# Rotary-attention transformer layers followed by a routed mixture-of-experts stage

A Trainium2 kernel in raw Bass, and a series of changes to it. Each change is traced through the code, then its result is given.

`layers_program` keeps the residual stream `h_all` in SBUF and runs 128 layer-and-sample items through a software pipeline, where one `slot` works on several items at different stages. PE does the transposes and matmuls into eight PSUM banks, ACT does the exponential, GELU and copies, DVE does norms, row maxima and residual adds, Pool does powers and row adds, and SP issues the loads and the moves into `qstack` and `kstack`. `experts_program` then takes 64 tiles through a norm, a sigmoid router, gated expert products and a down projection, and stores the result. Each engine has its own program, with static slots at both ends and a `Fori` of four slots per trip between them. Counting semaphores order the engines, mostly rising by one per item or step and by 16 per DMA.

## The inputs

The reference program's inputs, by name, type and shape:

~~~text
L0_attn_x: float32 [32, 256, 128]
L0_attn_Wq: float32 [4, 128, 128]
L0_attn_bq: float32 [4, 128]
L0_attn_Wk: float32 [4, 128, 128]
L0_attn_bk: float32 [4, 128]
L0_attn_Wv: float32 [4, 128, 128]
L0_attn_bv: float32 [4, 128]
L0_attn_Wo: float32 [4, 128, 128]
L0_attn_bo: float32 [4, 128]
L0_attn_u_bias: float32 [4, 16, 8]
L0_attn_W1: float32 [4, 512, 128]
L0_attn_b1: float32 [4, 512]
L0_attn_W2: float32 [4, 128, 512]
L0_attn_b2: float32 [4, 128]
L0_attn_ln1_w: float32 [4, 128]
L0_attn_ln1_b: float32 [4, 128]
L0_attn_ln2_w: float32 [4, 128]
L0_attn_ln2_b: float32 [4, 128]
L0_ffn_router_w: float32 [16, 128]
L0_ffn_correction_bias: float32 [16]
L0_ffn_gate_w: float32 [16, 128, 32]
L0_ffn_up_w: float32 [16, 128, 32]
L0_ffn_down_w: float32 [16, 32, 128]
L0_ffn_shared_gate_w: float32 [256, 128]
L0_ffn_shared_up_w: float32 [256, 128]
L0_ffn_shared_down_w: float32 [128, 256]
~~~

## The kernel

This version passes the check below. Parts that the changes do not touch are left out, as marked.

~~~python
from contextlib import ExitStack
import numpy as np
import concourse.bass as bass
from concourse import mybir
F32 = mybir.dt.float32
BF16 = mybir.dt.bfloat16
ALU = mybir.AluOpType
ACT = mybir.ActivationFunctionType
AX_X = mybir.AxisListType.X
B, S, D = 32, 256, 128
H, HD = 16, 8
LAYERS, DI = 4, 512
T = S // 128
N = LAYERS * B
FC = DI // 128
SCALE = HD ** -0.5
PARTS_Q = (0, 0, 0, 1, 1, 2)
PARTS_K = (0, 1, 2, 0, 1, 0)
NB = len(PARTS_Q)
ROT0 = NB * HD
MROW = 2 * NB * HD
STACK = MROW + 2
RING = 4
STEPS = 12
PR = 6
VW = 32
MASK = -1.0e30
STACK_DMAS = 3 * NB
PER = 4
E, G, EH = 16, 4, 32
HS = 256
NT = B * T
GU = E * EH + HS
HIGH, LOW = 3.0e38, -3.0e38
def wait_alone(eng, sem, value, apart):
    if not isinstance(value, int):
        eng.wait_ge(sem, value)
        eng.sem_inc(apart, 1)
    elif value > 0:
        eng.wait_ge(sem, value)
def at_least(eng, sem, value):
    if not isinstance(value, int) or value > 0:
        eng.wait_ge(sem, value)
def capped(value, most):
    return min(value, most) if isinstance(value, int) else value
def bf16_parts(x):
    import ml_dtypes
    parts = []
    for _ in range(3):
        p = x.astype(ml_dtypes.bfloat16)
        parts.append(p)
        x = x - p.astype(np.float64)
    return parts
def position_tables():
    import ml_dtypes
    inv = (1.0 / np.float32(10000.0) ** (np.arange(0, HD, 2, dtype=np.float32) / np.float32(HD))).astype(np.float64)
    angle = np.arange(S, dtype=np.float64)[:, None] * inv[None, :]
    sin, cos = np.sin(angle), np.cos(angle)
    turn = np.zeros((128, 2, T, 2 * 64), np.float32)
    for t in range(T):
        rows = slice(t * 128, t * 128 + 128)
        s64 = np.repeat(sin[rows], H, axis=1)
        c64 = np.repeat(cos[rows], H, axis=1)
        turn[:, 0, t] = np.concatenate([s64, s64], axis=1)
        turn[:, 1, t] = np.concatenate([c64, -c64], axis=1)
    key = np.concatenate([cos, sin], axis=1).T
    parts = bf16_parts(key)
    stack = np.concatenate([parts[p] for p in PARTS_K] + [np.ones((2, S), ml_dtypes.bfloat16)], axis=0)
    q, k = np.arange(128)[:, None], np.arange(128)[None, :]
    mask = np.tile(np.where(k > q, np.float32(MASK), np.float32(0)), (1, 4)).astype(ml_dtypes.bfloat16)
    return {
        "c_turn": turn.reshape(128, -1),
        "c_keys": np.ascontiguousarray(stack),
        "c_mask": np.ascontiguousarray(mask),
        "c_maskT": np.ascontiguousarray(np.tile(mask[:, 0:128].T, (1, 4))),
        "c_eye": np.eye(128, dtype=np.float32),
        "c_eyeb": np.eye(128).astype(ml_dtypes.bfloat16),
    }
def layers_program(nc, a, h_all):
    with ExitStack() as ctx:
        def sb(name, shape, dt=F32):
            return ctx.enter_context(nc.sbuf_tensor(name, shape, dt))
        def sem(name):
            return ctx.enter_context(nc.semaphore(name))
        bank = ctx.enter_context(nc.psum_tensor("bank", [128, 8, 512], F32))
        def bank16(i):
            return bank[:, i, :].bitcast(BF16)
# ... lines 88 to 93 left out
        b_o = sb("b_o", [128, LAYERS, D])
        b_2 = sb("b_2", [128, LAYERS, D])
        ln_cols = sb("ln_cols", [128, LAYERS, 4])
        b_1 = sb("b_1", [128, LAYERS, FC])
        turn = sb("turn", [128, 2, T, D])
        mask = sb("mask", [128, 4, 128], BF16)
        maskT = sb("maskT", [128, 4, 128], BF16)
        eye = sb("eye", [128, 128])
        eyeb = sb("eyeb", [128, 128], BF16)
        expo = sb("expo", [128, 16])
        stats0 = sb("stats0", [128, PER * T, 6])
        mv0 = sb("mv0", [128, PER * T, 2])
        ve0 = sb("ve0", [128, PER * T])
        rstd0 = sb("rstd0", [128, PER * T])
        stats1 = sb("stats1", [128, T, 6])
        mv1 = sb("mv1", [128, T, 2])
# ... lines 110 to 118 left out
        parts = sb("parts", [128, T, 3, 3, D], BF16)
        base = sb("base", [128, 2, 3, 3, S], BF16)
        v_tok = sb("v_tok", [128, RING, T, D])
        v_pad = sb("v_pad", [128, 2, T, H, VW])
        qstack = sb("qstack", [STACK, RING, H, S], BF16)
        kstack = sb("kstack", [STACK, RING, H, S], BF16)
        negmax = sb("negmax", [128, 2, T, H])
        negparts = sb("negparts", [128, T, 2, H], BF16)
        negrows = sb("negrows", [2 * H, S], BF16)
        probs = sb("probs", [128, PR, 512])
        ctxT_raw = sb("ctxT_raw", [128, 4, S])
        rsum = sb("rsum", [128, T, H])
# ... lines 131 to 136 left out
        xn2 = sb("xn2", [128, T, D])
        xn2T = sb("xn2T", [128, S])
        hidden = sb("hidden", [128, FC, S])
        x_landed = sem("x_landed")
        consts_landed = sem("consts_landed")
        keys_landed = sem("keys_landed")
        prefilled = sem("prefilled")
        zeros_filled = sem("zeros_filled")
        apart_dve, apart_pool, apart_sp = (sem(f"apart_{e}") for e in ("dve", "pool", "sp"))
        stats0_done = sem("stats0_done")
        mv0_ready = sem("mv0_ready")
        ve0_ready = sem("ve0_ready")
        rstd0_ready = sem("rstd0_ready")
# ... lines 150 to 172 left out
        neg_split = sem("neg_split")
        neg_turned = sem("neg_turned")
        negrows_ready = sem("negrows_ready")
        negrows_landed = sem("negrows_landed")
        scoresT_done = sem("scoresT_done")
        exp_done = sem("exp_done")
        context_done = sem("context_done")
        context_out = sem("context_out")
        context_turned = sem("context_turned")
        rsum_ready = sem("rsum_ready")
        ctx_ready = sem("ctx_ready")
        ctx_turned = sem("ctx_turned")
        ctxT_ready = sem("ctxT_ready")
        proj_done = sem("proj_done")
        bo_added = sem("bo_added")
        h1_ready = sem("h1_ready")
        stats2_done = sem("stats2_done")
        mv2_ready = sem("mv2_ready")
# ... lines 191 to 200 left out
        x_tiles = a["x"].rearrange("b (t p) d -> p b t d", p=128)
        X_DMAS = B // PER
        def mod(n, m):
            return n % m
        def layer(n):
            return n // B
        CONST_DMAS = 14
        FIRST_LOOP, LAST_LOOP = 2, 31
        LAST_SLOT = N + 5
        def slots(eng, slot):
            for s in range(-1, 4 * FIRST_LOOP):
                slot(s, s % 4)
            with eng.Fori(FIRST_LOOP, LAST_LOOP) as g:
                for u in range(4):
                    slot(4 * g + u, u)
            for s in range(4 * LAST_LOOP, LAST_SLOT):
                slot(s, s % 4)
        def live(n):
            return not isinstance(n, int) or 0 <= n < N
        block = ctx.enter_context(nc.Block())
        @block.sync
        def _(sp):
            sp.dma_start(eye[:], a["c_eye"]).then_inc(consts_landed, 16)
            for c in range(X_DMAS):
                w = B // X_DMAS
                sp.dma_start(h_all[:, c * w:(c + 1) * w], x_tiles[:, c * w:(c + 1) * w]).then_inc(x_landed, 16)
            sp.dma_start(eyeb[:], a["c_eyeb"]).then_inc(consts_landed, 16)
            sp.dma_start(w_qkv[:], a["w_qkv"].rearrange("l p n -> p l n")).then_inc(consts_landed, 16)
            sp.dma_start(ln_cols[:], a["ln_cols"].rearrange("p (l c) -> p l c", l=LAYERS)).then_inc(consts_landed, 16)
            sp.dma_start(b_qkv[:], a["b_qkv"].rearrange("(o l) n -> o l n", o=1).broadcast_to([128, LAYERS, 3 * D])).then_inc(consts_landed, 16)
            sp.dma_start(b_u[:], a["u"].rearrange("(o l) n -> o l n", o=1).broadcast_to([128, LAYERS, D])).then_inc(consts_landed, 16)
            sp.dma_start(turn[:], a["c_turn"].rearrange("p (a t n) -> p a t n", a=2, t=T)).then_inc(consts_landed, 16)
            sp.dma_start(mask[:], a["c_mask"].rearrange("p (a n) -> p a n", a=4)).then_inc(consts_landed, 16)
            sp.dma_start(maskT[:], a["c_maskT"].rearrange("p (a n) -> p a n", a=4)).then_inc(consts_landed, 16)
            for r in range(RING):
                sp.dma_start(kstack[ROT0:STACK, r],
                             a["c_keys"].rearrange("p (o n) -> p o n", o=1).broadcast_to([STACK - ROT0, H, S])
                             ).then_inc(keys_landed, 16)
            sp.dma_start(b_o[:], a["bo"].rearrange("(o l) n -> o l n", o=1).broadcast_to([128, LAYERS, D])).then_inc(consts_landed, 16)
            sp.dma_start(b_2[:], a["b2"].rearrange("(o l) n -> o l n", o=1).broadcast_to([128, LAYERS, D])).then_inc(consts_landed, 16)
            sp.dma_start(w_o[:], a["w_o"].rearrange("l p n -> p l n")).then_inc(consts_landed, 16)
            sp.dma_start(b_1[:], a["b_1"].rearrange("p (l c) -> p l c", l=LAYERS)).then_inc(consts_landed, 16)
            sp.dma_start(w_2[:], a["w_2"].rearrange("l (c p) n -> p l c n", p=128)).then_inc(consts_landed, 16)
            sp.dma_start(w_1[:], a["w_1"][0]).then_inc(w1_landed, 16)
            def slot(s, u):
                n, r = s - 3, (u - 3) % RING
                if live(n):
                    wait_alone(sp, negrows_ready, n + 1, apart_sp)
                    for i in range(2):
                        sp.dma_start(qstack[MROW + i:MROW + i + 1, r], negrows[i * H:(i + 1) * H, :]
                                     ).then_inc(negrows_landed, 16)
                n, r = s - 1, (u - 1) % RING
                if live(n):
                    wait_alone(sp, base_ready, 3 * (n + 1), apart_sp)
                    wait_alone(sp, scoresT_done, STEPS * (n - 3), apart_sp)
                    for c in range(NB):
                        rows = slice(c * HD, (c + 1) * HD)
                        rot_rows = slice(ROT0 + c * HD, ROT0 + (c + 1) * HD)
                        p = r % 2
                        sp.dma_start(qstack[rows, r], base[:, p, PARTS_Q[c], 0]).then_inc(stack_landed[r], 16)
                        sp.dma_start(kstack[rows, r], base[:, p, PARTS_K[c], 1]).then_inc(stack_landed[r], 16)
                        sp.dma_start(qstack[rot_rows, r], base[:, p, PARTS_Q[c], 2]).then_inc(stack_landed[r], 16)
            def next_w1(ly):
                sp.wait_ge(up_done, 2 * B * ly)
                sp.dma_start(w_1[:], a["w_1"][ly]).then_inc(w1_landed, 16)
# ... lines 266 to 284 left out
        def _(pe):
# ... lines 286 to 291 left out
            def f2(n, t):
# ... lines 293 to 296 left out
                pe.matmul(bank[:, b, 0:3 * D], xn1T[:, t * 128:(t + 1) * 128], w_qkv[:, layer(n)],
                          start=True, stop=True).then_inc(qkv_done, 1)
            def f3(n, j):
                b = 5 + j % 2
# ... lines 301 to 311 left out
                for src in range(3):
                    for t in range(T):
                        last = pe.transpose(o[:, src, t], parts[:, t, j, src], eyeb[:])
                last.then_inc(parts_turned, 1)
            def m_bank(n, u, k):
                r = u % RING
                if k == 0:
                    pe.wait_ge(stack_landed[r], 16 * STACK_DMAS * (n // RING + 1))
                at_least(pe, max_done, STEPS * n + k - 1)
                b = k % 2
                if k < 4:
                    pe.matmul(bank[:, b, :], eyeb[:], mask[:], start=True, stop=True)
                    for i in range(4):
                        hd = 4 * k + i
                        last = pe.matmul(bank[:, b, i * 128:(i + 1) * 128], qstack[0:MROW, r, hd, 0:128],
                                         kstack[0:MROW, r, hd, 0:128], start=False, stop=True,
                                         skip_group_check=True)
                else:
                    two = bank[:, b, :].rearrange("p (h k) -> p h k", h=2)
                    pe.matmul(two[:, :, 128:256], eyeb[:], mask[:, 0:2], start=True, stop=True)
                    for i in range(2):
                        hd = 2 * (k - 4) + i
                        last = pe.matmul(two[:, i], qstack[0:MROW, r, hd, 128:256], kstack[0:MROW, r, hd, :],
                                         start=False, stop=True, skip_group_check=True)
                last.then_inc(scores_done, 1)
            def m1(n):
# ... lines 338 to 341 left out
                for t in range(T):
                    last = pe.transpose(bank16(6)[0:2 * H, t * 128:(t + 1) * 128],
                                        negparts[:, t].rearrange("p a h -> p (a h)"), eyeb[:])
                last.then_inc(neg_turned, 1)
            def a_bank(n, u, k):
                r = u % RING
                if k == 0:
                    pe.wait_ge(negrows_landed, 32 * (n + 1))
                at_least(pe, exp_done, STEPS * n + k - 1)
                b = 2 + k % 2
                grp, kind = k // 3, k % 3
                if kind < 2:
                    two = bank[:, b, :].rearrange("p (h q) -> p h q", h=2)
                    pe.matmul(two[:, :, 0:128], eyeb[:], maskT[:, 0:2], start=True, stop=True)
                    for i in range(2):
                        hd = 4 * grp + 2 * kind + i
                        last = pe.matmul(two[:, i], kstack[:, r, hd, 0:128], qstack[:, r, hd, :],
                                         start=False, stop=True, skip_group_check=True)
                else:
                    pe.matmul(bank[:, b, :], eyeb[:], maskT[:], start=True, stop=True)
                    for i in range(4):
                        hd = 4 * grp + i
                        last = pe.matmul(bank[:, b, i * 128:(i + 1) * 128], kstack[:, r, hd, 128:256],
                                         qstack[:, r, hd, 128:256], start=False, stop=True, skip_group_check=True)
                last.then_inc(scoresT_done, 1)
            def pv(n, u, grp):
                pe.wait_ge(exp_done, STEPS * n + 3 * grp + 3)
                if grp == 0:
                    pe.wait_ge(vpad_ready, n + 1)
                if grp % 2 == 0:
                    at_least(pe, context_out, 2 * n + grp // 2)
                v = u % 2
                c0 = (grp % 2) * S
                for i in range(4):
                    hd = 4 * grp + i
                    p0 = probs[:, (3 * grp + i // 2) % PR, (i % 2) * S:(i % 2 + 1) * S]
                    pe.matmul(bank[32 * i:32 * i + VW, 4, c0:c0 + S], v_pad[:, v, 0, hd], p0,
                              start=True, stop=True, skip_group_check=True)
                for i in range(4):
                    hd = 4 * grp + i
                    p1 = probs[:, (3 * grp + 2) % PR, i * 128:(i + 1) * 128]
                    last = pe.matmul(bank[32 * i:32 * i + VW, 4, c0 + 128:c0 + S], v_pad[:, v, 1, hd], p1,
                                     start=False, stop=True, skip_group_check=True)
                last.then_inc(context_done, 1)
            def b1(n, t):
                if t == 0:
                    pe.wait_ge(context_out, 2 * (n + 1))
                    at_least(pe, h2_ready, n)
                else:
                    pe.wait_ge(ctx_ready, 2 * n + 1)
                for grp in range(4):
                    last = pe.transpose(bank[:, 7, grp * 128:(grp + 1) * 128],
                                        ctxT_raw[:, grp, t * 128:(t + 1) * 128], eye[:])
                last.then_inc(context_turned, 1)
            def b2(n):
                pe.wait_ge(ctx_ready, 2 * (n + 1))
                for t in range(T):
                    last = pe.transpose(bank[:, 7, t * 128:(t + 1) * 128], ctx_tok[:, t], eye[:])
                last.then_inc(ctx_turned, 1)
            def b3(n):
# ... lines 402 to 424 left out
            def b6(n):
# ... lines 426 to 430 left out
                last.then_inc(down_done, 1)
            pe.wait_ge(consts_landed, 16 * CONST_DMAS)
            pe.wait_ge(keys_landed, 16 * RING)
            pe.wait_ge(prefilled, 2)
            def slot(s, u):
                for k in range(STEPS):
                    if live(s - 2):
                        m_bank(s - 2, u - 2, k)
                    if k < 4 and live(s - 4):
                        a_bank(s - 4, u - 4, k + 8)
                    if k >= 4 and live(s - 3):
                        a_bank(s - 3, u - 3, k - 4)
                    if k == 9 and live(s - 3):
                        pv(s - 3, u - 3, 0)
                    if k in (0, 3, 6) and live(s - 4):
                        pv(s - 4, u - 4, 1 + k // 3)
                    if k == 0 and live(s):
                        f1(s)
                    if k == 1 and live(s - 3):
                        m1(s - 3)
                    if k in (2, 3) and live(s):
                        f2(s, k - 2)
                    if k == 2 and live(s - 5):
                        b4(s - 5)
                    if k == 3 and live(s - 5):
                        b5(s - 5, 0)
                    if k == 4 and live(s - 5):
                        b5(s - 5, 1)
                    if k == 7 and live(s - 5):
                        b6(s - 5)
                    if k in (8, 9) and live(s - 4):
                        b1(s - 4, k - 8)
                    if k == 10 and live(s - 4):
                        b2(s - 4)
                    if k == 11 and live(s - 4):
                        b3(s - 4)
                    if k in (8, 9, 10) and live(s):
                        f3(s, k - 8)
            slots(pe, slot)
        @block.scalar
        def _(act):
            def exp_bank(n, k):
                act.wait_ge(scoresT_done, STEPS * n + k + 1)
                at_least(act, context_done, 4 * n + (k - PR) // 3 + 1)
                act.activation(probs[:, k % PR], bank[:, 2 + k % 2, :], ACT.Exp, scale=SCALE).then_inc(exp_done, 1)
            def xn1T_out(n):
                act.wait_ge(xn1_turned, n + 1)
# ... lines 478 to 500 left out
            def gelu(n):
                for c in range(FC):
# ... lines 503 to 505 left out
                    act.activation(hidden[:, c], bank[:, 7 - c // 2, (c % 2) * S:(c % 2 + 1) * S], ACT.Gelu,
                                   bias=b_1[:, layer(n), c:c + 1]).then_inc(gelu_done, 1)
            act.wait_ge(consts_landed, 16 * CONST_DMAS)
            def slot(s, u):
                for k in range(STEPS):
                    if k < 4 and live(s - 4):
                        exp_bank(s - 4, k + 8)
                    if k >= 4 and live(s - 3):
                        exp_bank(s - 3, k - 4)
                    if k == 0 and live(s):
                        xn1T_out(s)
                    if k == 1 and live(s - 4):
                        context_copy(s - 4, 0)
                    if k == 7 and live(s - 4):
                        context_copy(s - 4, 1)
                    if k == 2 and live(s - 5):
                        xn2T_out(s - 5)
                    if k == 5 and live(s - 5):
                        gelu(s - 5)
                    if k == 10 and live(s - 4):
                        ctxT_out(s - 4)
                    if k in (8, 9, 10) and live(s):
                        parts_out(s, u, k - 8)
            slots(act, slot)
        @block.vector
        def _(dve):
            dve.memset(expo[:], -0.5).then_inc(prefilled, 1)
            dve.wait_ge(x_landed, 16 * X_DMAS)
            with dve.Fori(0, B // PER) as c:
                for i in range(PER * T):
                    last = dve.bn_stats(stats0[:, i], h_all[:, c * PER + i // T, i % T])
                last.then_inc(stats0_done, 1)
                wait_alone(dve, stats0_done, c + 1, apart_dve)
                for i in range(PER * T):
                    last = dve.bn_aggr(mv0[:, i], stats0[:, i])
                last.then_inc(mv0_ready, 1)
                dve.wait_ge(rstd0_ready, c + 1)
                for i in range(PER * T):
                    tile = h_all[:, c * PER + i // T, i % T]
                    last = dve.tensor_scalar(tile, tile, mv0[:, i, 0:1], rstd0[:, i:i + 1], ALU.subtract, ALU.mult)
                last.then_inc(ln0_done, 1)
            dve.wait_ge(ln0_done, B // PER)
            def norm_stats(stats, mv, stats_sem, mv_sem, n):
                b = mod(n, B)
                for t in range(T):
                    last = dve.bn_stats(stats[:, t], h_all[:, b, t])
                last.then_inc(stats_sem, 1)
                wait_alone(dve, stats_sem, n + 1, apart_dve)
                for t in range(T):
                    last = dve.bn_aggr(mv[:, t], stats[:, t])
                last.then_inc(mv_sem, 1)
            def norm_apply(xn, mv, rstd, rstd_sem, used_sem, xn_sem, n):
                b = mod(n, B)
                dve.wait_ge(rstd_sem, n + 1)
                at_least(dve, used_sem, n)
                for t in range(T):
                    dve.tensor_scalar(xn[:, t], h_all[:, b, t], mv[:, t, 0:1], rstd[:, t:t + 1],
                                      ALU.subtract, ALU.mult).then_inc(xn_sem, 1)
            def stats_1(n):
                norm_stats(stats1, mv1, stats1_done, mv1_ready, n)
            def apply_1(n):
                norm_apply(xn1, mv1, rstd1, rstd1_ready, xn1_turned, xn1_ready, n)
            def stats_2(n):
                wait_alone(dve, h1_ready, n + 1, apart_dve)
                norm_stats(stats2, mv2, stats2_done, mv2_ready, n)
            def apply_2(n):
                norm_apply(xn2, mv2, rstd2, rstd2_ready, xn2_turned, xn2_ready, n)
            def qkv_out(n, u, t):
                dve.wait_ge(qkv_done, 2 * n + t + 1)
                at_least(dve, rot_ready, n)
# ... lines 576 to 593 left out
            def max_bank(n, u, k):
                dve.wait_ge(scores_done, STEPS * n + k + 1)
                p = u % 2
                if k < 4:
                    o, i = negmax[:, p, 0, 4 * k:4 * k + 4], bank[:, k % 2, :].rearrange("p (h c) -> p h c", h=4)
                else:
                    j = 2 * (k - 4)
                    o, i = negmax[:, p, 1, j:j + 2], bank[:, k % 2, :].rearrange("p (h c) -> p h c", h=2)
                dve.tensor_reduce(o, i, AX_X, ALU.max, negate=True).then_inc(max_done, 1)
            def neg_parts(n, u):
                dve.wait_ge(max_done, STEPS * (n + 1))
                at_least(dve, neg_turned, n)
                m = negmax[:, u % 2]
# ... lines 607 to 622 left out
            def resid_1(n):
# ... lines 624 to 626 left out
                h = h_all[:, b].rearrange("p t c -> p (t c)")
                dve.tensor_tensor(h, bank[:, 7, 0:S], h, ALU.add).then_inc(h1_ready, 1)
            def resid_2(n):
                b = mod(n, B)
# ... lines 631 to 633 left out
                dve.tensor_tensor(h, bank[:, 7, 0:S], h, ALU.add).then_inc(h2_ready, 1)
            dve.wait_ge(consts_landed, 16 * CONST_DMAS)
            def slot(s, u):
                if live(s - 3):
                    neg_parts(s - 3, u - 3)
                for k in range(STEPS):
                    if live(s - 2):
                        max_bank(s - 2, u - 2, k)
                    if k == 1 and live(s - 5):
                        apply_2(s - 5)
                    if k == 1 and live(s - 3):
                        negrows_out(s - 3)
                    if k in (2, 3) and live(s):
                        qkv_out(s, u, k - 2)
                    if k == 4 and live(s):
                        split(s, 0, 2, qk_split)
                    if k == 5 and live(s + 1):
                        stats_1(s + 1)
                    if k == 7 and live(s):
                        dve.wait_ge(rot_ready, s + 1)
                        split(s, 2, 3, rot_split)
                    if k == 7 and live(s - 5):
                        resid_2(s - 5)
                    if k in (8, 9) and live(s - 4):
                        divide(s - 4, k - 8)
                    if k == 10 and live(s + 1):
                        apply_1(s + 1)
                    if k == 11 and live(s - 4):
                        resid_1(s - 4)
                        stats_2(s - 4)
            slots(dve, slot)
        @block.gpsimd
        def _(pool):
# ... lines 667 to 670 left out
            with pool.Fori(0, B // PER) as c:
                wait_alone(pool, mv0_ready, c + 1, apart_pool)
                pool.tensor_scalar(ve0[:], mv0[:, :, 1], 1e-5, None, ALU.add).then_inc(ve0_ready, 1)
                pool.wait_ge(ve0_ready, c + 1)
                pool.tensor_tensor(rstd0[:], ve0[:], expo[:, 0:PER * T], ALU.pow).then_inc(rstd0_ready, 1)
            pool.wait_ge(consts_landed, 16 * CONST_DMAS)
            def power(ve, mv, rstd, mv_sem, ve_sem, rstd_sem, n):
                wait_alone(pool, mv_sem, n + 1, apart_pool)
                pool.tensor_scalar(ve[:], mv[:, :, 1], 1e-6, None, ALU.add).then_inc(ve_sem, 1)
                pool.wait_ge(ve_sem, n + 1)
                pool.tensor_tensor(rstd[:], ve[:], expo[:, 0:T], ALU.pow).then_inc(rstd_sem, 1)
            def turned(n):
                pool.wait_ge(qk_ready, 2 * (n + 1))
# ... lines 684 to 694 left out
            def v_padded(n, u):
                pool.wait_ge(v_ready, 2 * (n + 1))
                wait_alone(pool, context_done, 4 * (n - 1), apart_pool)
                pool.tensor_copy(v_pad[:, u % 2, :, :, 0:HD],
                                 v_tok[:, u % RING].rearrange("p t (h w) -> p t h w", w=HD)
                                 ).then_inc(vpad_ready, 1)
            def add_row(n, rows, read_sem, value, added_sem):
                pool.wait_ge(read_sem, value)
                h = h_all[:, mod(n, B)]
                pool.tensor_tensor(h, h, rows[:, layer(n)].unsqueeze(1).broadcast_to([128, T, D]), ALU.add
                                   ).then_inc(added_sem, 1)
            def slot(s, u):
                for k in range(STEPS):
                    if k == 0 and live(s - 5):
                        power(ve2, mv2, rstd2, mv2_ready, ve2_ready, rstd2_ready, s - 5)
                    if k == 2 and live(s - 5):
                        add_row(s - 5, b_2, xn2_ready, 2 * (s - 4), b2_added)
                    if k == 3 and live(s):
                        turned(s)
                    if k == 6 and live(s + 1):
                        power(ve1, mv1, rstd1, mv1_ready, ve1_ready, rstd1_ready, s + 1)
                    if k == 8 and live(s - 2):
                        v_padded(s - 2, u - 2)
                    if k == 9 and live(s - 4):
                        add_row(s - 4, b_o, xn1_ready, 2 * (s - 3), bo_added)
            slots(pool, slot)
def experts_program(nc, a, h_all, out):
    with ExitStack() as ctx:
        def sb(name, shape, dt=F32):
            return ctx.enter_context(nc.sbuf_tensor(name, shape, dt))
        def sem(name):
            return ctx.enter_context(nc.semaphore(name))
        bank = ctx.enter_context(nc.psum_tensor("ebank", [128, 8, 512], F32))
# ... lines 728 to 730 left out
        bias_rows = sb("bias_rows", [128, E])
        eye = sb("eeye", [128, 128])
        expo = sb("eexpo", [128, 1])
        XR = 4
# ... lines 735 to 760 left out
        gated = sb("gated", [128, GU])
        act_all = sb("act_all", [128, 2, GU])
        hw = sb("hw", [128, 2, E * EH])
        hT = sb("hT", [128, GU // 128, 128])
        ot = sb("ot", [128, XR, D])
        weights_landed = sem("weights_landed")
        apart_dve, apart_pool, apart_sp = (sem(f"eapart_{e}") for e in ("dve", "pool", "sp"))
        xin_landed = [sem(f"xin_landed{i}") for i in range(XR)]
        filled = sem("filled")
        x1_ready = sem("x1_ready")
        stats_done = sem("estats_done")
        mv_ready = sem("emv_ready")
        ve_ready = sem("eve_ready")
        rstd_ready = sem("erstd_ready")
# ... lines 775 to 778 left out
        score_ready = sem("score_ready")
        route = sem("route")
        combine_ready = sem("combine_ready")
        in_done = sem("in_done")
# ... lines 783 to 788 left out
        down_done = sem("edown_done")
        out_ready = sem("out_ready")
        out_landed = [sem(f"out_landed{i}") for i in range(XR)]
        h_tiles = h_all[:].rearrange("p b t d -> p (b t) d")
        x_tiles = a["x"].rearrange("b (t p) d -> (b t) p d", p=128)
        out_tiles = out.rearrange("b (t p) d -> (b t) p d", p=128)
        WEIGHT_DMAS = 5
        ROUTE = 17
        FIRST, LAST = 1, 15
        def live(n):
            return not isinstance(n, int) or 0 <= n < NT
        def slots(eng, slot):
            for s in range(-2, 4 * FIRST):
                slot(s, s % 4)
            with eng.Fori(FIRST, LAST) as g:
                for u in range(4):
                    slot(4 * g + u, u)
            for s in range(4 * LAST, NT + 1):
                slot(s, s % 4)
        block = ctx.enter_context(nc.Block())
        @block.sync
        def _(sp):
            sp.dma_start(eye[:], a["c_eye"]).then_inc(weights_landed, 16)
            def load(n, u):
                if live(n):
                    r = u % XR
                    wait_alone(sp, x1_ready, n - XR + 1, apart_sp)
                    sp.dma_start(xin[:, r], x_tiles[n]).then_inc(xin_landed[r], 16)
            load(0, 0)
            load(1, 1)
            sp.dma_start(w_router[:], a["router"]).then_inc(weights_landed, 16)
            sp.dma_start(bias_rows[:], a["correction"].rearrange("(o e) -> o e", o=1).broadcast_to([128, E])
                         ).then_inc(weights_landed, 16)
            sp.dma_start(w_in[:], a["w_in"]).then_inc(weights_landed, 16)
            sp.dma_start(w_down[:], a["w_down"].rearrange("(c p) n -> p c n", p=128)).then_inc(weights_landed, 16)
            def slot(s, u):
                if not (isinstance(s, int) and s < -2):
                    load(s + 4, u + 4)
                if live(s - 1):
                    r = (u - 1) % XR
                    wait_alone(sp, out_ready, s, apart_sp)
                    sp.dma_start(out_tiles[s - 1], ot[:, r]).then_inc(out_landed[r], 16)
            slots(sp, slot)
            for r in range(XR):
                sp.wait_ge(out_landed[r], 16 * (NT // XR))
        @block.tensor
        def _(pe):
            pe.wait_ge(weights_landed, 16 * WEIGHT_DMAS)
            def x_turn(n):
                pe.wait_ge(xn_ready, n + 1)
                at_least(pe, score_ready, n)
                pe.transpose(bank[:, 6, 0:128], xn[:], eye[:]).then_inc(xn_turned, 1)
            def router(n, u):
                pe.wait_ge(xT_ready, n + 1)
                pe.matmul(bank[:, 6, 0:E], xT[:, u % 2], w_router[:], start=True, stop=True
                          ).then_inc(logits_done, 1)
            def product(n, u, i):
                if i == 0:
                    at_least(pe, act_ready, n - 1)
                last = pe.matmul(bank[:, 3 * (u % 2) + i, :], xT[:, u % 2], w_in[:, i * 512:(i + 1) * 512],
                                 start=True, stop=True)
                if i == 2:
                    last.then_inc(in_done, 1)
            def h_turn(n, u, half):
                if half == 0:
                    pe.wait_ge(hw_ready, n + 1)
                    pe.wait_ge(act_ready, n + 1)
                    at_least(pe, out_ready, n)
                else:
                    pe.wait_ge(hT_ready, 2 * n + 1)
                for i in range(3):
                    c = 3 * half + i
                    src = hw[:, u % 2, c * 128:(c + 1) * 128] if c < E * EH // 128 else \
                        act_all[:, u % 2, c * 128:(c + 1) * 128]
                    last = pe.transpose(bank[:, 7, i * 128:(i + 1) * 128], src, eye[:])
                last.then_inc(h_turned, 1)
            def down(n):
                pe.wait_ge(hT_ready, 2 * (n + 1))
                for c in range(GU // 128):
                    last = pe.matmul(bank[:, 7, 0:D], hT[:, c], w_down[:, c], start=(c == 0),
                                     stop=(c == GU // 128 - 1))
                last.then_inc(down_done, 1)
            def slot(s, u):
                if live(s + 1):
                    x_turn(s + 1)
                if live(s - 1):
                    h_turn(s - 1, u - 1, 0)
                if live(s):
                    product(s, u, 0)
                if live(s - 1):
                    h_turn(s - 1, u - 1, 1)
                if live(s + 1):
                    router(s + 1, u + 1)
                if live(s):
                    product(s, u, 1)
                    product(s, u, 2)
                if live(s - 1):
                    down(s - 1)
            slots(pe, slot)
        @block.scalar
        def _(act):
            def slot(s, u):
                n = s + 1
                if live(n):
                    act.wait_ge(xn_turned, n + 1)
                    at_least(act, in_done, n - 1)
                    act.copy(xT[:, (u + 1) % 2], bank[:, 6, 0:128]).then_inc(xT_ready, 1)
                n = s - 1
                if live(n):
                    for half in range(2):
                        act.wait_ge(h_turned, 2 * n + half + 1)
                        if half == 0:
                            at_least(act, down_done, n)
                        act.copy(hT[:, 3 * half:3 * half + 3].rearrange("p c n -> p (c n)"), bank[:, 7, 0:384]
                                 ).then_inc(hT_ready, 1)
                n = s + 1
                if live(n):
                    act.wait_ge(logits_done, n + 1)
                    at_least(act, combine_ready, n - 1)
                    act.activation(score[:, (u + 1) % 2], bank[:, 6, 0:E], ACT.Sigmoid).then_inc(score_ready, 1)
                if live(s):
                    act.wait_ge(in_done, s + 1)
                    at_least(act, gated_ready, s - 1)
                    b = 3 * (u % 2)
                    act.activation(gate_sig[:, u % 2], bank[:, b:b + 3].rearrange("p b c -> p (b c)")[:, 0:GU],
                                   ACT.Sigmoid).then_inc(sig_ready, 1)
            slots(act, slot)
        @block.vector
        def _(dve):
# ... lines 918 to 921 left out
            dve.memset(cand[:, E:E + 4], HIGH)
            dve.memset(crep[:], HIGH).then_inc(filled, 1)
            dve.wait_ge(filled, 1)
            dve.wait_ge(weights_landed, 16 * WEIGHT_DMAS)
            def residual(n, u):
                r = u % XR
                dve.wait_ge(xin_landed[r], 16 * (n // XR + 1))
                dve.tensor_tensor(h_tiles[:, n], xin[:, r], h_tiles[:, n], ALU.add).then_inc(x1_ready, 1)
                wait_alone(dve, x1_ready, n + 1, apart_dve)
                dve.bn_stats(stats[:], h_tiles[:, n]).then_inc(stats_done, 1)
                wait_alone(dve, stats_done, n + 1, apart_dve)
                dve.bn_aggr(mv[:], stats[:]).then_inc(mv_ready, 1)
            def norm(n):
                dve.wait_ge(rstd_ready, n + 1)
                at_least(dve, xn_turned, n)
                dve.tensor_scalar(xn[:], h_tiles[:, n], mv[:, 0:1], rstd[:, 0:1], ALU.subtract, ALU.mult
                                  ).then_inc(xn_ready, 1)
            def routing(n, u):
                sc = score[:, u % 2]
                step = [0]
                def link(ins):
                    step[0] += 1
                    ins.then_inc(route, 1)
                    wait_alone(dve, route, ROUTE * n + step[0], apart_dve)
                dve.wait_ge(score_ready, n + 1)
                link(dve.tensor_tensor(sb16[:], sc, bias_rows[:], ALU.add))
                v = sb16[:].rearrange("p (g a b) -> p g a b", g=G, a=2)
                dve.tensor_tensor(pairs[:, 0], v[:, :, 0], v[:, :, 1], ALU.max)
                link(dve.tensor_tensor(pairs[:, 1], v[:, :, 0], v[:, :, 1], ALU.min))
                dve.tensor_tensor(tops[:, 0], pairs[:, 0, :, 0], pairs[:, 0, :, 1], ALU.max)
# ... lines 952 to 982 left out
            def result(n, u):
                r = u % XR
                dve.wait_ge(down_done, n + 1)
                if not (isinstance(n, int) and n < XR):
                    dve.wait_ge(out_landed[r], 16 * (n // XR))
                dve.tensor_tensor(ot[:, r], bank[:, 7, 0:D], h_tiles[:, n], ALU.add).then_inc(out_ready, 1)
            def slot(s, u):
                if live(s + 2):
                    residual(s + 2, u + 2)
                if live(s + 1):
                    routing(s + 1, u + 1)
                if live(s + 2):
                    norm(s + 2)
                if live(s):
                    gating(s, u)
                if live(s - 1):
                    result(s - 1, u - 1)
            slots(dve, slot)
        @block.gpsimd
        def _(pool):
            pool.wait_ge(filled, 1)
            def slot(s, u):
                n = s + 2
                if live(n):
                    wait_alone(pool, mv_ready, n + 1, apart_pool)
                    pool.tensor_scalar(ve[:], mv[:, 1:2], 1e-5, None, ALU.add).then_inc(ve_ready, 1)
                    pool.wait_ge(ve_ready, n + 1)
                    pool.tensor_tensor(rstd[:], ve[:], expo[:], ALU.pow).then_inc(rstd_ready, 1)
                if live(s):
                    pool.wait_ge(combine_ready, s + 1)
                    pool.wait_ge(act_ready, s + 1)
                    at_least(pool, h_turned, 2 * (s - 1))
                    pool.tensor_tensor(hw[:, u % 2].rearrange("p (e h) -> p e h", e=E),
                                       act_all[:, u % 2, 0:E * EH].rearrange("p (e h) -> p e h", e=E),
                                       combine[:, u % 2].unsqueeze(2).broadcast_to([128, E, EH]), ALU.mult
                                       ).then_inc(hw_ready, 1)
            slots(pool, slot)
def kernel(**inputs):
    import concourse.bacc as bacc
    from concourse.bass_utils import run_bass_kernel_spmd
    def i(name):
        return np.asarray(inputs[name])
    def feature_major(w):
        return w.reshape(LAYERS, H, HD, D).transpose(0, 2, 1, 3).reshape(LAYERS, D, D)
    def feature_major_row(b):
        return b.reshape(LAYERS, H, HD).transpose(0, 2, 1).reshape(LAYERS, D)
# ... lines 1029 to 1054 left out
    a = {name[3:]: nc.dram_tensor(name, x.shape, mybir.dt.from_np(x.dtype), kind="ExternalInput").ap()
         for name, x in arrays.items()}
    out = nc.dram_tensor("out", (B, S, D), F32, kind="ExternalOutput").ap()
    with nc.sbuf_tensor("h_all", [128, B, T, D], F32) as h_all:
# ... lines 1059 to 1063 left out
~~~

## The check

Each version is built for the chip and then run in the instruction-level simulator with its race detector on. The run must end, and the outputs must be finite and agree with the reference within bounds. A version can fail by a data race (a PSUM bank conflict among them), a semaphore race, a deadlock, NaN or inf, wrong values, a read of memory that it has not written, or a refusal by the build. The simulator fills memory that was never written with NaN and refuses most reads of bytes that still belong to an earlier tile.

## Change 1, to the kernel above

~~~diff
--- before.py
+++ after.py
@@ -376,7 +376,7 @@
                     hd = 4 * grp + i
                     p0 = probs[:, (3 * grp + i // 2) % PR, (i % 2) * S:(i % 2 + 1) * S]
                     pe.matmul(bank[32 * i:32 * i + VW, 4, c0:c0 + S], v_pad[:, v, 0, hd], p0,
-                              start=True, stop=True, skip_group_check=True)
+                              start=True, stop=False, skip_group_check=True)
                 for i in range(4):
                     hd = 4 * grp + i
                     p1 = probs[:, (3 * grp + 2) % PR, i * 128:(i + 1) * 128]
@@ -530,12 +530,12 @@
         @block.vector
         def _(dve):
             dve.memset(expo[:], -0.5).then_inc(prefilled, 1)
-            dve.wait_ge(x_landed, 16 * X_DMAS)
             with dve.Fori(0, B // PER) as c:
+                dve.wait_ge(x_landed, 16 * (c + 1))
                 for i in range(PER * T):
                     last = dve.bn_stats(stats0[:, i], h_all[:, c * PER + i // T, i % T])
                 last.then_inc(stats0_done, 1)
-                wait_alone(dve, stats0_done, c + 1, apart_dve)
+                dve.wait_ge(stats0_done, c + 1)
                 for i in range(PER * T):
                     last = dve.bn_aggr(mv0[:, i], stats0[:, i])
                 last.then_inc(mv0_ready, 1)
@@ -550,7 +550,7 @@
                 for t in range(T):
                     last = dve.bn_stats(stats[:, t], h_all[:, b, t])
                 last.then_inc(stats_sem, 1)
-                wait_alone(dve, stats_sem, n + 1, apart_dve)
+                dve.wait_ge(stats_sem, n + 1)
                 for t in range(T):
                     last = dve.bn_aggr(mv[:, t], stats[:, t])
                 last.then_inc(mv_sem, 1)
@@ -566,7 +566,7 @@
             def apply_1(n):
                 norm_apply(xn1, mv1, rstd1, rstd1_ready, xn1_turned, xn1_ready, n)
             def stats_2(n):
-                wait_alone(dve, h1_ready, n + 1, apart_dve)
+                dve.wait_ge(h1_ready, n + 1)
                 norm_stats(stats2, mv2, stats2_done, mv2_ready, n)
             def apply_2(n):
                 norm_apply(xn2, mv2, rstd2, rstd2_ready, xn2_turned, xn2_ready, n)
~~~

The change clears `stop` on the first `pv` matmuls, moves DVE's `x_landed` wait into the chunk loop with a growing count, and replaces three `wait_alone` calls with plain waits. Two things are to be checked: whether `x_landed` at `16 * (c + 1)` guarantees that every `h_all` tile of chunk `c` has landed, and whether the `stats0_done`, `stats_sem` and `h1_ready` waits still hold back their readers.

`X_DMAS = B // PER` is 8. SP issues the eight `h_all` loads back to back, each with `.then_inc(x_landed, 16)`, 128 in all. At `c = 0` DVE passes `dve.wait_ge(x_landed, 16 * (c + 1))` at 16, and `bn_stats` reads `h_all[:, 0]` to `h_all[:, 3]`.

The Trainium skill's page "DMA: Bandwidth & Descriptors" states that a 128-partition DMA runs on 16 engines that each add 1 independently, so a partial count on a semaphore shared by several DMAs in flight identifies none of them. Two engines done with their shares of all eight loads give 2 × 8 = 16, while the other 14 may have landed nothing of chunk 0. Only 128, at `c = 7`, is unambiguous.

`stats0_done`, `stats_sem` and `h1_ready` rise by one per trip or item and are awaited at `c + 1` or `n + 1`; the plain `wait_ge` still precedes each reader on DVE. The `stop=False` in `pv` comes into play only after this loop. The first `x_landed` wait is a semaphore race, on a chip as well.

Verdict: it fails with a semaphore race.

Result: the version failed with a semaphore race.

~~~text
SemaphoreRace: DVE (I-11456) waits for semaphore $100 x_landed >= 16, which can be met by SP (I-53) (incremented it to 16) and also by SP (I-60) (incremented it to 128): on hardware the wait may pass after either.
~~~

## Change 2, to the kernel above

~~~diff
--- before.py
+++ after.py
@@ -324,7 +324,7 @@
                     for i in range(4):
                         hd = 4 * k + i
                         last = pe.matmul(bank[:, b, i * 128:(i + 1) * 128], qstack[0:MROW, r, hd, 0:128],
-                                         kstack[0:MROW, r, hd, 0:128], start=False, stop=True,
+                                         kstack[0:MROW, r, hd, 0:128], start=False, stop=(i == 3),
                                          skip_group_check=True)
                 else:
                     two = bank[:, b, :].rearrange("p (h k) -> p h k", h=2)
~~~

In the `k < 4` branch of `m_bank`, the four per-head matmuls that add onto the mask now set `stop` only on the last one instead of on each. Two things are to be checked: whether all four column ranges of the bank are complete and readable when `max_bank` passes `scores_done`, and whether each `start=False` matmul still accumulates onto the mask values whatever its `stop` flag.

For each `k < 4`, `pe.matmul(bank[:, b, :], eyeb[:], mask[:], start=True, stop=True)` writes all 512 columns. Four matmuls then cover columns 0–127, 128–255, 256–383 and 384–511, and `last.then_inc(scores_done, 1)` sits on the fourth. The Trainium skill's page "PSUM — Partial Sum Buffer" states that matmuls complete in program order, so this one increment covers all five. `max_bank` waits for `STEPS * n + k + 1`, the increment of this `k`. The mask matmul opens and closes its own group, and the four others carry `skip_group_check=True`, so no checked group stands open at the read.

The same page states that a matmul without the first flag adds where the written bit is set, and that the last flag has no observable effect. The mask matmul sets the bits of all 512 columns on all 128 partitions. None of the four has `start=True`, so none clears them, and each adds its product once to the mask in its own 128 columns. The sums are unchanged.

Verdict: it passes the check.

Result: the version passed the check.

## Change 3, to the kernel above

~~~diff
--- before.py
+++ after.py
@@ -764,7 +764,6 @@
         hT = sb("hT", [128, GU // 128, 128])
         ot = sb("ot", [128, XR, D])
         weights_landed = sem("weights_landed")
-        apart_dve, apart_pool, apart_sp = (sem(f"eapart_{e}") for e in ("dve", "pool", "sp"))
         xin_landed = [sem(f"xin_landed{i}") for i in range(XR)]
         filled = sem("filled")
         x1_ready = sem("x1_ready")
@@ -812,7 +811,7 @@
             def load(n, u):
                 if live(n):
                     r = u % XR
-                    wait_alone(sp, x1_ready, n - XR + 1, apart_sp)
+                    wait_alone(sp, x1_ready, n - XR + 1, weights_landed)
                     sp.dma_start(xin[:, r], x_tiles[n]).then_inc(xin_landed[r], 16)
             load(0, 0)
             load(1, 1)
@@ -826,7 +825,7 @@
                     load(s + 4, u + 4)
                 if live(s - 1):
                     r = (u - 1) % XR
-                    wait_alone(sp, out_ready, s, apart_sp)
+                    wait_alone(sp, out_ready, s, weights_landed)
                     sp.dma_start(out_tiles[s - 1], ot[:, r]).then_inc(out_landed[r], 16)
             slots(sp, slot)
             for r in range(XR):
@@ -927,9 +926,9 @@
                 r = u % XR
                 dve.wait_ge(xin_landed[r], 16 * (n // XR + 1))
                 dve.tensor_tensor(h_tiles[:, n], xin[:, r], h_tiles[:, n], ALU.add).then_inc(x1_ready, 1)
-                wait_alone(dve, x1_ready, n + 1, apart_dve)
+                wait_alone(dve, x1_ready, n + 1, filled)
                 dve.bn_stats(stats[:], h_tiles[:, n]).then_inc(stats_done, 1)
-                wait_alone(dve, stats_done, n + 1, apart_dve)
+                wait_alone(dve, stats_done, n + 1, filled)
                 dve.bn_aggr(mv[:], stats[:]).then_inc(mv_ready, 1)
             def norm(n):
                 dve.wait_ge(rstd_ready, n + 1)
@@ -942,7 +941,7 @@
                 def link(ins):
                     step[0] += 1
                     ins.then_inc(route, 1)
-                    wait_alone(dve, route, ROUTE * n + step[0], apart_dve)
+                    wait_alone(dve, route, ROUTE * n + step[0], filled)
                 dve.wait_ge(score_ready, n + 1)
                 link(dve.tensor_tensor(sb16[:], sc, bias_rows[:], ALU.add))
                 v = sb16[:].rearrange("p (g a b) -> p g a b", g=G, a=2)
@@ -1004,7 +1003,7 @@
             def slot(s, u):
                 n = s + 2
                 if live(n):
-                    wait_alone(pool, mv_ready, n + 1, apart_pool)
+                    wait_alone(pool, mv_ready, n + 1, filled)
                     pool.tensor_scalar(ve[:], mv[:, 1:2], 1e-5, None, ALU.add).then_inc(ve_ready, 1)
                     pool.wait_ge(ve_ready, n + 1)
                     pool.tensor_tensor(rstd[:], ve[:], expo[:], ALU.pow).then_inc(rstd_ready, 1)
~~~

The change removes the three `apart` semaphores of `experts_program` and has `wait_alone` increment `weights_landed` on SP and `filled` on DVE and Pool instead. Two things are to be checked: whether every wait for `16 * WEIGHT_DMAS` on `weights_landed` is passed only after all five weight loads landed, and whether `filled` can take increments from both DVE and Pool without disturbing its waits for 1.

`wait_alone` calls `sem_inc` only for a value that is not an `int`, which means inside `eng.Fori(FIRST, LAST)`; slots −2 to 3 add nothing. The five weight loads bring `weights_landed` to 5 × 16 = 80, the value PE and DVE wait for before their first slot. SP's first extra increment is in slot 4. Before it, SP's slot 1 waited for `out_ready` at 1, which `result` raises on DVE after PE's `down(0)` raised `down_done`. Both engines had therefore passed their wait while only the loads had counted, so 80 meant five complete loads.

`filled` reaches 1 through `dve.memset(crep[:], HIGH).then_inc(filled, 1)`, and DVE and Pool each wait for 1 ahead of their slots. Their extra increments start in their loops, after their own wait. DVE's slot −2 also runs `norm(0)`, which needs `rstd_ready` at 1, raised by Pool only after `pool.wait_ge(filled, 1)`. Pool's slot −2 in turn needs `mv_ready` at 1, raised by DVE's `residual(0)` after its own wait. Both waits are over before either engine adds anything, so the order of the later increments cannot affect them.

Verdict: it passes the check.

Result: the version passed the check.
